# A change to a kernel

A Trainium2 kernel in Tile. Each change is traced through the code before it is run; then its result is given, and at the end why.

## The inputs

From the reference program:

~~~python
kernel_name = 'mk_conv_preact_d2_conv_nchw64_e1c7c7'
def setup_inputs(seed: int = 0):
    np.random.seed(seed)
    _w = jnp.asarray
    def _rec_inputs():
        import jax
        import jax.numpy as jnp
        _gk = jax.random.key(seed)
        x = -0.0006537 + 1.001 * jax.random.normal(jax.random.fold_in(_gk, 1), (4, 64, 96, 96), jnp.float32)
        return x
    x = _rec_inputs()
    def _L0_conv_setup():
        import jax, jax.numpy as jnp
        import numpy as np
        key = jax.random.key(seed)
        ks = jax.random.split(key, 10)
        B, C, H, W = (4, 64, 96, 96)
        C8 = C // 8
        R = C // 16
        s = 0.05
        return {'x': jax.random.normal(ks[0], (B, C, H, W), dtype=jnp.float32), 'wq': jax.random.normal(ks[1], (C8, C), dtype=jnp.float32) * s, 'bq': jnp.zeros((C8,), dtype=jnp.float32), 'wk': jax.random.normal(ks[2], (C8, C), dtype=jnp.float32) * s, 'bk': jnp.zeros((C8,), dtype=jnp.float32), 'wv': jax.random.normal(ks[3], (C, C), dtype=jnp.float32) * s, 'bv': jnp.zeros((C,), dtype=jnp.float32), 'ca_w1': jax.random.normal(ks[4], (R, C), dtype=jnp.float32) * s, 'ca_w2': jax.random.normal(ks[5], (C, R), dtype=jnp.float32) * s}
    _L0_conv_all = _L0_conv_setup()
    _L0_conv_in = {k: v for k, v in _L0_conv_all.items() if k in ('wq', 'bq', 'wk', 'bk', 'wv', 'bv', 'ca_w1', 'ca_w2', )}
    del _L0_conv_all
    def _L1_conv_setup():
        import jax, jax.numpy as jnp
        import numpy as np
        key = jax.random.key(seed)
        ks = jax.random.split(key, 5)
        B, C_in, C_out, H, W, k = (16, 64, 64, 256, 256, 16)
        scale = 1.0 / (C_in * C_out)
        return {'u': jax.random.normal(ks[0], (B, C_in, H, W), dtype=jnp.float32), 'W_pos_re': scale * jax.random.normal(ks[1], (C_in, C_out, k, k), dtype=jnp.float32), 'W_pos_im': scale * jax.random.normal(ks[2], (C_in, C_out, k, k), dtype=jnp.float32), 'W_neg_re': scale * jax.random.normal(ks[3], (C_in, C_out, k, k), dtype=jnp.float32), 'W_neg_im': scale * jax.random.normal(ks[4], (C_in, C_out, k, k), dtype=jnp.float32)}
    _L1_conv_all = _L1_conv_setup()
    _L1_conv_in = {k: v for k, v in _L1_conv_all.items() if k in ('W_pos_re', 'W_pos_im', 'W_neg_re', 'W_neg_im', )}
    del _L1_conv_all
    return {
        "x": x,
        "L0_conv_wq": _L0_conv_in["wq"],
        "L0_conv_bq": _L0_conv_in["bq"],
        "L0_conv_wk": _L0_conv_in["wk"],
        "L0_conv_bk": _L0_conv_in["bk"],
        "L0_conv_wv": _L0_conv_in["wv"],
        "L0_conv_bv": _L0_conv_in["bv"],
        "L0_conv_ca_w1": _L0_conv_in["ca_w1"],
        "L0_conv_ca_w2": _L0_conv_in["ca_w2"],
        "L1_conv_W_pos_re": _L1_conv_in["W_pos_re"],
        "L1_conv_W_pos_im": _L1_conv_in["W_pos_im"],
        "L1_conv_W_neg_re": _L1_conv_in["W_neg_re"],
        "L1_conv_W_neg_im": _L1_conv_in["W_neg_im"],
    }
~~~

## The kernel

This version passes the check below. Parts that the changes do not touch are left out, as marked.

~~~python
from contextlib import ExitStack
import concourse.bass as bass
import concourse.tile as tile
from concourse import mybir
from concourse._compat import with_exitstack
F32 = mybir.dt.float32
F32R = mybir.dt.float32r
AF = mybir.ActivationFunctionType
ALU = mybir.AluOpType
AX = mybir.AxisListType
PSUM = bass.MemoryType.PSUM
P = 128
B, C, H, W = 4, 64, 96, 96
N = H * W
NPAIR = B // 2
C8 = C // 8
R = C // 16
KW = 16
KH = 32
NB = 512
NBLK = N // NB
NCH = N // P
TILES = 2 * NCH
SIZE, HEAD = 7, 3
DIRECT = 7
AHEAD = 6 * SIZE
ALL = NPAIR * NBLK * TILES
ENGINES = {mybir.EngineType.PE, mybir.EngineType.Activation, mybir.EngineType.DVE}
LAG = 8
SIDE = 4
U = KH * KW * 4
UPAD = 4 * SIDE
STRIP = 8 * W
SQ = 32
NSQ = H // SQ
NSTRIP = N // STRIP
ADDED = (6, 8, 10)
GN_EPS = 1e-5
QK = 4 * C8
FIRST = {"wq": P, "wk": P, "wv": P + QK, "pav": P, "bq": 1, "bk": 1, "low": 2, "nhalf": 1,
         "bv": P, "bqk": QK}
SECOND = {"w1": 2 * R, "w2": P, "ident": P, "fw": 2 * KW, "fh": 4 * KH, "gh": 2 * H, "gw": 4 * W}
PLACE, _at = {}, 0
for _name, _n in {**FIRST, **SECOND}.items():
    PLACE[_name] = slice(_at, _at + _n)
    _at += _n
NCONST = _at
NFIRST = sum(FIRST.values())
NSLOT = 6
NLATE = 3 * NSQ * P
@with_exitstack
def tile_kernel(ctx: ExitStack, tc: tile.TileContext, x, cst, late, spec, out):
# ... lines 53 to 55 left out
    const = ctx.enter_context(tc.tile_pool(name="const", bufs=1))
    xpool = ctx.enter_context(tc.tile_pool(name="xpool", bufs=1))
    small = ctx.enter_context(tc.tile_pool(name="small", bufs=2))
    dram = ctx.enter_context(tc.tile_pool(name="dram", bufs=1, space=bass.MemoryType.DRAM))
    cs = const.tile([P, NCONST], F32, tag="cs", name="cs")
    xs = []
    for p in range(NPAIR):
        xt = xpool.tile([P, N], F32, tag=f"x{p}", name=f"x{p}")
# ... lines 64 to 71 left out
    vT = xpool.tile([P, NCH, P], F32, tag="vT", name="vT")
    def named(name, rows=P):
        return cs[:rows, PLACE[name]]
    pav, nhalf, low_sb, ident = named("pav"), named("nhalf"), named("low"), named("ident")
    turn = [0]
    def evacuate(dst, src):
        turn[0] ^= 1
        if turn[0]:
            nc.vector.tensor_copy(dst, src)
        else:
            nc.scalar.copy(dst, src)
    def group_stats(stats, bank, name):
        mv = small.tile([P, 2], F32, tag=f"mv_{name}", name=f"mv_{name}", bufs=1)
        mr = small.tile([P, 2], F32, tag=f"mr_{name}", name=f"mr_{name}")
        t = small.tile([P, 1], F32, tag="t", name=f"t_{name}")
        def first():
            nc.vector.bn_aggr(mv, stats.rearrange("p s k -> p (s k)"))
        def second():
            pm = bank(f"pm_{name}")
            nc.tensor.matmul(pm[:, 0:1], pav, mv[:, 0:1], start=True, stop=True)
            nc.vector.tensor_copy(mr[:, 0:1], pm[:, 0:1])
            d = small.tile([P, 1], F32, tag="d", name=f"d_{name}")
            nc.vector.tensor_tensor(d, mv[:, 0:1], mr[:, 0:1], ALU.subtract)
            nc.vector.scalar_tensor_tensor(t, d, d, mv[:, 1:2], ALU.mult, ALU.add)
        def third():
            pv = bank(f"pv_{name}")
            last = nc.tensor.matmul(pv[:, 0:1], pav, t, start=True, stop=True)
            ve = small.tile([P, 1], F32, tag="ve", name=f"ve_{name}")
            nc.vector.tensor_scalar(ve, pv[:, 0:1], GN_EPS, None, ALU.add)
            nc.gpsimd.tensor_tensor(mr[:, 1:2], ve, nhalf, ALU.pow)
            return last
        return mr, [first, second, third], mv
    def normalize(dst, src, mr):
        nc.vector.tensor_scalar(dst, src, mr[:, 0:1], mr[:, 1:2], ALU.subtract, ALU.mult)
    class Layer1:
        def __init__(self, p, gate, bank, move, queues):
            self.p, self.gate, self.bank, self.move, self.queues = p, gate, bank, move, queues
            self.vd = dram.tile([KH, 32, KW * C], F32, tag=f"vd{p}", name=f"vd_{p}")
            self.vt = None
        def combine(self, s, old):
            cols = bass.ts(s, STRIP)
            nc.vector.scalar_tensor_tensor(xs[self.p][:, cols], xs[self.p][:, cols], self.gate,
                                           old, ALU.mult, ALU.add)
        def spread(self, mr):
            p = self.p
            self.rs = small.tile([P, 3, 2], F32, tag="rs", name=f"rs_{p}")
# ... lines 118 to 124 left out
            m = small.tile([P, 2], F32, tag="m", name=f"m_{p}")
# ... lines 126 to 129 left out
        def constant_mode(self):
            for part in range(2):
                rows = bass.ts(part, C)
                at = self.ut[rows, 2 * part:2 * part + 2]
                nc.vector.tensor_tensor(at, at, self.rs[rows, 2, :], ALU.add)
# ... lines 135 to 176 left out
    class Hidden(Layer1):
        def __init__(self, p, gate, bank, move, work):
            super().__init__(p, gate, bank, move, (nc.sync,) * 3)
            self.work = work
            self.stats = small.tile([P, 2 * NSTRIP, 6], F32, tag="stats1", name=f"stats1_{p}")
            self.olds, self.xts, self.ah = {}, {}, None
            self.xd = dram.tile([NSTRIP, P, STRIP], F32, tag=f"xd{p}", name=f"xd_{p}")
            self.ad = dram.tile([H, 2 * KW, P], F32, tag=f"ad{p}", name=f"ad_{p}")
            self.zd = dram.tile([H, 2 * KW, 2, C], F32, tag=f"zd{p}", name=f"zd_{p}")
        def more_room(self):
            room = self.work.tile([P, 2 * KW * P], F32, tag="ah", name=f"room_{self.p}")
            rooms = [room[:, bass.ts(i, KW * C)] for i in range(4)]
            self.wts = (self.wts + rooms[:3]) * (KH // 8)
            self.place_of_vt = lambda: rooms[3]
        def fetch(self, s):
            p = self.p
            self.olds[s] = self.work.tile([P, STRIP], F32, tag="old", bufs=2, name=f"old_{p}_{s}")
            nc.sync.dma_start(self.olds[s], xf[bass.ts(p, P), bass.ts(s, STRIP)])
        def result(self, s, x1d):
            cols, old = bass.ts(s, STRIP), self.olds[s]
            if s + 1 < NSTRIP:
                self.fetch(s + 1)
            self.combine(s, old)
            nc.sync.dma_start(x1d[:, cols], xs[self.p][:, cols])
            nc.vector.transpose(old, xs[self.p][:, cols])
            nc.sync.dma_start(self.xd[s], old)
            for i in (2 * s, 2 * s + 1):
                nc.vector.bn_stats(self.stats[:, i, :], xs[self.p][:, bass.ts(i, STRIP // 2)])
        def turned(self, s):
            self.xts[s] = self.work.tile([W, STRIP // W * P], F32, tag="xT", bufs=2,
                                         name=f"xT_{self.p}_{s}")
            for n in range(NSQ):
                nc.sync.dma_start(
                    self.xts[s][bass.ts(n, SQ), :].rearrange("w (h k c) -> w h k c", k=4, c=SQ),
                    self.xd[s].rearrange("(k w) (h n c) -> n w h k c", k=4, n=NSQ, c=SQ)[n])
        def stats_steps(self):
            mr, steps, _ = group_stats(self.stats, self.bank, f"l1_{self.p}")
            return steps + [lambda: self.spread(mr)]
        def along_w(self, m):
# ... lines 216 to 220 left out
            ae = self.work.tile([P, NB], F32, tag="ae", bufs=2, name=f"ae_{self.p}_{m}")
            self.move(ae, pa)
            if self.ah is None:
                self.ah = self.work.tile([P, 2 * KW * P], F32, tag="ah", name=f"ah_{self.p}")
# ... lines 225 to 231 left out
        def along_h(self, b):
# ... lines 233 to 245 left out
            t = self.work.tile([P, NB], F32, tag="ae", bufs=2, name=f"t_{self.p}_{b}")
# ... lines 247 to 254 left out
        def weights(self, rows):
            for h in rows:
                nc.sync.dma_start(self.wts[h], spec[h])
        def back_h(self, e, half, b):
            first = e * KW + half * (KW // 2)
            ks, rows = slice(first, first + KW // 2), bass.ts(b, 2 * KH)
            pz = self.bank(f"pz_{self.p}_{b}_{e}_{half}")
            nc.tensor.matmul(pz[:H, :], named("gh")[rows, bass.ts(e, H)],
                             self.vt[rows, bass.ts(half, KW // 2 * C)], start=True, stop=True)
            zt = self.work.tile([P, NB], F32, tag="ae", bufs=2, name=f"zt_{self.p}_{b}_{first}")
            self.move(zt[:H, :], pz[:H, :])
            nc.sync.dma_start(self.zd[:, ks, b, :],
                                     zt[:H, :].rearrange("h (k o) -> h k o", o=C))
            if b == 1:
                for j in range(4):
                    nc.sync.dma_start(
                        self.z[32 * j + first:32 * j + first + KW // 2, :, :],
                        self.zd[j::4, ks, :, :].rearrange("h k b o -> k h (b o)"))
        def back_w(self, i, x1d):
            s = i // 2
            cols = bass.ts(s, STRIP)
            if i % 2 == 0:
                self.old = self.work.tile([P, STRIP], F32, tag="old", bufs=2,
                                          name=f"x1_{self.p}_{s}")
                nc.sync.dma_start(self.old, x1d[:, cols])
            py = self.bank(f"py_{self.p}_{i}")
            for b in range(2):
                nc.tensor.matmul(py[bass.ts(b, C), :4 * W], self.z[:, i, bass.ts(b, C)],
                                 named("gw"), start=True, stop=True)
            o = self.old[:, bass.ts(i % 2, 4 * W)]
            nc.vector.tensor_tensor(o, py[:, :4 * W], o, ALU.add)
            if i % 2:
                nc.sync.dma_start(outf[bass.ts(self.p, P), cols], self.old)
    with tc.tile_pool(name="work", bufs=1) as work, \
            tc.tile_pool(name="kv", bufs=1) as kvp, \
            tc.tile_pool(name="q", bufs=2) as qp, \
            tc.tile_pool(name="att", bufs=1) as attp, \
            tc.tile_pool(name="ps_s", bufs=1, space=PSUM) as ps_s:
        banks = ps_s.tile([P, 8, NB], F32, tag="banks", name="banks")
        spare = [0]
        at = attp.tile([P, 14, NB], F32, tag="at", name="at")
        kT = kvp.tile([P, NBLK, NB // 2], F32R, tag="kT", name="kT")
        split = [dram.tile([NBLK, QK, 3, NB], F32, tag=f"qk{p}", name=f"qk_{p}") for p in range(NPAIR)]
        def bank_a(name):
            return banks[:, spare[0], :]
        def halves(src, bias, name):
            shape = [P, src.shape[-1]]
            u = qp.tile(shape, F32, tag="turned", name=f"full_{name}")
            h = qp.tile(shape, F32R, tag="t", name=f"high_{name}", bufs=1)
            nc.vector.tensor_scalar(u, src, bias, None, ALU.add)
            nc.vector.tensor_copy(h, u)
            return u, h
        projected = [None]
        attended = [None]
        mark = [None]
        def low_or_high(dst, u, h, is_low):
            mark[0] = nc.vector.scalar_tensor_tensor(dst, h.bitcast(F32), is_low, u,
                                                     ALU.mult, ALU.add)
        def later(step):
            with tc.issue_after(mark[0].ins):
                step()
        def keys(p, s):
            pp = bank_a(f"pk_{p}_{s}")
            for e in range(2):
                cols = bass.ts(e, P // 2)
                projected[0] = nc.tensor.matmul(
                    pp[cols, :NB // 2], named("wk")[:, cols],
                    xs[p][:, bass.ts(2 * s + e, NB // 2)], start=True, stop=True)
            ku, kh = halves(pp[:, :NB // 2], named("bk"), f"k_{p}_{s}")
            low_or_high(kT[:, s, :], ku, kh, low_sb[:, 1:2])
        def values_of(p, s, width=P + QK):
            pp = banks[:, spare[0]:spare[0] + 2, :2 * width].rearrange(
                "p h (a m) -> p h a m", a=2)
            src = xs[p][:, bass.ts(s, NB)].rearrange("p (a m h) -> p a h m", a=2, h=2)
            for h in range(2):
                for a in range(2):
                    for e in range(2):
                        projected[0] = nc.tensor.matmul(
                            pp[bass.ts(e, P // 2), h, a, :], src[:, a, h, bass.ts(e, P // 2)],
                            named("wv")[:, :width], start=True, stop=True)
            def values():
                nc.vector.tensor_tensor(
                    vT[:, 4 * s:4 * s + 4, :].rearrange("p (h a) m -> p h a m", h=2),
                    pp[:, :, :, :P],
                    named("bv").unsqueeze(1).unsqueeze(1).to_broadcast([P, 2, 2, P]), ALU.add)
            if width == P:
                return values()
            u = qp.tile([P, 2, 2, QK], F32, tag="u", name=f"u_{p}_{s}", bufs=1)
            t = qp.tile([P, 3, 2, 2, QK], F32R, tag="t", name=f"t_{p}_{s}", bufs=1)
            nc.vector.tensor_tensor(
                u, pp[:, :, :, P:].rearrange("p h a m -> p a h m"),
                named("bqk").unsqueeze(1).unsqueeze(1).to_broadcast([P, 2, 2, QK]), ALU.add)
            values()
            of = u.rearrange("p a h (b t o) -> p t b (a h) o", b=2, t=2)
            pieces = [(of[:, 1, b].unsqueeze(3).to_broadcast([P, 4, C8, 2]),
                       t[:, b].rearrange("p a h (l o y) -> p l (a h) o y", l=2, y=2))
                      for b in range(2)]
            pieces += [(of[:, 0].rearrange("p b k o -> p k b o"),
                        t[:, 2].rearrange("p a h (b o l) -> p l (a h) b o", b=2, l=2))]
            for whole, to in pieces:
                nc.vector.tensor_copy(to[:, 0], whole)
                nc.vector.tensor_tensor(to[:, 1], whole, to[:, 0].bitcast(F32), ALU.subtract)
            turned = qp.tile([P, 3, 2, NB // 8], F32, tag="turned", name=f"turned_{p}_{s}")
            nc.vector.transpose(turned.rearrange("p k a (m h) -> p (k a) h m", h=2),
                                t.rearrange("p k a h m -> p (k a) h m").bitcast(F32))
            for g in range(4):
                nc.sync.dma_start(
                    split[p][s].rearrange("r k (a g m) -> g r (k a) m", a=2, g=4)[g],
                    turned[bass.ts(g, QK)].rearrange("r k a m -> r (k a) m"))
        def known_keys(p, s):
            for r in range(4):
                nc.gpsimd.dma_start(
                    kT[bass.ts(r, QK), s, :].bitcast(F32),
                    split[p][s][:, r % 2, bass.ts(r // 2, NB // 2)])
        def queries(p, n):
            q = qp.tile([P, NB], F32R, tag="q", name=f"q_{p}_{n}")
            for i in range(8):
                nc.sync.dma_start(
                    q[bass.ts(i, QK // 2), :].bitcast(F32),
                    split[p][n][bass.ts(i // 2 % 2, QK // 2), 2, :])
            return q
        def first_queries():
            pq = bank_a("pq_first")
            projected[0] = nc.tensor.matmul(pq, named("wq"), xs[0][:, :NB], start=True, stop=True)
            qu, qh = at[:, 12, :], at[:, 13, :].bitcast(F32R)
            nc.vector.tensor_scalar(qu, pq, named("bq"), None, ALU.add)
            nc.vector.tensor_copy(qh, qu)
            q = qp.tile([P, NB], F32R, tag="q", name="q_first")
            low_or_high(q, qu, qh, low_sb[:, 0:1])
            return q
        def energies(t):
            for i in range(total[t] - sizes[t], total[t]):
                r = 32 * (i % 4)
                nc.tensor.matmul(banks[:, bank_of(i), :],
                                 kT[r:r + 32, i % TILES // 8, :].rearrange(
                                     "r (m h) -> r h m", h=2)[:, i // 4 % 2],
                                 ask[i // TILES][r:r + 32, :], start=True, stop=True)
        def bank_of(i):
            return order[burst[i]][i - total[burst[i]] + sizes[burst[i]]]
        def parts(t):
            head = heads[t]
            for lo, part in ((0, order[t][:head]), (head, order[t][head:])):
                if part:
                    yield 7 * (t % 2) + lo, min(part), len(part)
        def place(i):
            of, bank, _ = next(p for p in parts(burst[i]) if p[1] <= bank_of(i) < p[1] + p[2])
            return of + bank_of(i) - bank
        def sigmoids(t):
            for of, bank, n in parts(t):
                nc.scalar.activation(at[:, of:of + n, :], banks[:, bank:bank + n, :], AF.Sigmoid)
        def values_times(t):
            h = done[t - 1] if t else 0
            while h < done[t]:
                n = 1 if h % 2 or h + 1 == done[t] else 2
                yield h // 2, slice(h % 2 * NB // 2, (h % 2 + n) * NB // 2)
                h += n
        def attend(items):
            for pair, cols in items:
                n, j = divmod(pair, NCH)
                acc = banks[:, 7 - n % 2 * 7, :]
                for b in range(2):
                    half = slice(b * C, (b + 1) * C)
                    attended[0] = nc.tensor.matmul(
                        acc[half, cols], vT[:, j, half], at[:, place(2 * pair + b), cols],
                        start=(j == 0), stop=(j == NCH - 1 and cols.stop == NB))
                if j == NCH - 1 and cols.stop == NB:
                    p, m = divmod(n, NBLK)
                    blk = xs[p][:, bass.ts(m, NB)]
                    nc.vector.scalar_tensor_tensor(blk, acc, 1.0, blk, ALU.mult, ALU.add,
                                                   accum_out=sums[p][:, m:m + 1])
                    mark[0] = nc.vector.tensor_reduce(maxs[p][:, m:m + 1], blk, AX.X, ALU.max)
        def stats_of(p):
            stats = small.tile([P, NBLK, 6], F32, tag="stats", name=f"stats0_{p}")
            mr, steps, mv = group_stats(stats, bank_a, f"l0_{p}")
            each = [lambda s=s: nc.vector.bn_stats(stats[:, s, :], xs[p][:, bass.ts(s, NB)])
                    for s in range(NBLK)]
            norm = [lambda s=s: normalize(xs[p][:, bass.ts(s, NB)], xs[p][:, bass.ts(s, NB)], mr)
                    for s in range(NBLK)]
            return each + steps, norm, mv
        sums = [small.tile([P, NBLK], F32, tag=f"sums{p}", name=f"sums_{p}") for p in range(2)]
        maxs = [small.tile([P, NBLK], F32, tag=f"maxs{p}", name=f"maxs_{p}") for p in range(2)]
        def after(p):
            f = small.tile([P, 2], F32, tag="f", name=f"f_{p}")
            hid = small.tile([2 * R, 2], F32, tag="hid", name=f"hid_{p}")
            gate = small.tile([P, 1], F32, tag="gate", name=f"gate_{p}")
            def means():
                tot = small.tile([P, 1], F32, tag="tot", name=f"tot_{p}")
                nc.vector.tensor_reduce(tot, sums[p], AX.X, ALU.add)
                nc.vector.tensor_scalar(f[:, 0:1], tot, 1.0 / N, None, ALU.mult)
                nc.vector.tensor_reduce(f[:, 1:2], maxs[p], AX.X, ALU.max)
            def hidden():
                ph = bank_a(f"ph_{p}")
                nc.tensor.matmul(ph[:2 * R, 0:2], named("w1"), f, start=True, stop=True)
                nc.vector.tensor_scalar(hid, ph[:2 * R, 0:2], 0.0, None, ALU.max)
            def gates():
                pg = bank_a(f"pg_{p}")
                projected[0] = nc.tensor.matmul(pg[:, 0:2], named("w2", 2 * R), hid,
                                                start=True, stop=True)
                gsum = small.tile([P, 1], F32, tag="gsum", name=f"gsum_{p}")
                nc.vector.tensor_reduce(gsum, pg[:, 0:2], AX.X, ALU.add)
                nc.scalar.activation(gate, gsum, AF.Sigmoid)
            return gate, [means, hidden, gates], f
        def warm(s, n=NB):
            return nc.tensor.matmul(banks[:, 7, :n], xs[0][:, s * NB:s * NB + P], xs[0][:, s * NB:s * NB + n],
                                    start=True, stop=True)
        each, norm0, _ = stats_of(0)
        for s, step in enumerate(each):
            last = step()
            if s < NBLK:
                warm(s, NB // 2)
        with tc.issue_after(last.ins):
            warm(NBLK - 3)
        def warm_behind():
            with tc.issue_after(projected[0].ins):
                warm(NBLK - 1, NB // 2)
        norm0[0]()
        norm0[1]()
        spare[0] = 2
        keys(0, 0)
        warm_behind()
        spare[0] = 3
        q = first_queries()
        warm_behind()
        spare[0] = 0
        values_of(0, 0, P)
        warm_behind()
        together, alone, ends = {}, {}, {}
        def end(t, step):
            ends.setdefault(t, []).append(step)
        chain, ready, started = [], [0], [0]
        def follow(own, step, wait=1, since=0):
            chain.append((own, step, wait, since))
        early = []
        def fetch():
            held = xpool.tile([P, N], F32, tag="x0", name="w_early")
            early.extend(held[:, bass.ts(i, KW * C)] for i in range(9))
            for i, w in enumerate(early):
                nc.gpsimd.dma_start(w, spec[NSLOT + i])
        def second_layer(first):
            gate, steps, _ = after(0)
            end(first + 1, steps[0])
            for step in steps[1:]:
                follow(True, step, 2)
            l1 = Hidden(0, gate, bank_a, lambda dst, src: nc.vector.tensor_copy(dst, src), work)
            x1d = dram.tile([P, N], F32, tag="x1", name="x1d")
            end(first + 3, lambda: l1.fetch(0))
            for s in range(NSTRIP):
                end(first + 7 + 6 * s, lambda s=s: l1.result(s, x1d))
                end(first + 9 + 6 * s, lambda s=s: l1.turned(s))
            for m in range(H // 16):
                follow(True, lambda m=m: l1.along_w(m), 1, 22 + 12 * m)
            stats = l1.stats_steps()
            follow(None, stats[0])
            for step in stats[1:]:
                follow(True, step, 2)
            def workspace():
                ws = xpool.tile([P, N], F32, tag="x0", name="ws")
                l1.ut = ws[:, :U + UPAD]
                rows = [ws[:, U + UPAD + KW * C * i:U + UPAD + KW * C * (i + 1)]
                        for i in range(6)]
                l1.wts = rows[:5]
                l1.vms = [rows[5]] * (KH // 4)
                l1.z = ws[:, U + UPAD:U + UPAD + 3072].rearrange("q (h m) -> q h m", m=P)
                l1.weights(range(5))
            def more_room():
                l1.more_room()
                l1.weights(range(5, 8))
                l1.constant_mode()
            def mixing(q, half):
                l1.mix(q, half)
                if half and q + 2 < KH // 4:
                    l1.weights(range(4 * q + 8, 4 * q + 12))
            follow(None, workspace)
            for b in range(2):
                follow(True, lambda b=b: l1.along_h(b), 2)
            follow(None, more_room)
            for q in range(KH // 4):
                for half in range(2):
                    follow(True, lambda q=q, half=half: mixing(q, half), 2)
            for i in range(8):
                follow(True, lambda i=i: l1.back_h(i // 4, i // 2 % 2, i % 2), 2 if i else 7)
            for i in range(H // 4):
                follow(False, lambda i=i: l1.back_w(i, x1d), 2 if i else 9)
            follow(None, fetch, 30)
        each, norm1, mv1 = stats_of(1)
        again = vT.rearrange("p j m -> p (j m)")
        kept = [TILES * (NPAIR * NBLK - 1) + 2 * (STRIP // P) * (s + 1) for s in range(NSTRIP)]
        ask, asked, known, valued, normal, renewed, again_at = {0: q}, 1, 2, 2, 3, 0, 0
        heads = [HEAD]
        sizes, total, order, done, block, edges = [5], [5], [list(range(2, 7))], [], [], set()
        way = 1
        together[-1] = [None]
        while len(done) < len(sizes):
            t, was = len(done), done[-1] if done else 0
            n = max(1, -(-was // TILES))
            edge = TILES * n
            crossing = edge < min(ALL, total[t] - 1)
            block.append(n if crossing else n - 1)
            if crossing:
                edges.add(t)
                for i in range(4):
                    if n >= 10 and 4 * (n - 10) + i < NBLK:
                        end(t + 2 + i, norm1[4 * (n - 10) + i])
                    if 4 * (n - 1) + i <= NBLK:
                        end(t + 2 + i, each[4 * (n - 1) + i])
                if n in (6, 7):
                    alone[t + 3] = each[NBLK + n - 5]
                if n == NBLK:
                    second_layer(t)
                    ready[0] = started[0] = t
            elif total[t] < ALL:
                steps = together.setdefault(t, [])
                if known < DIRECT and known <= (total[t] + 2 * SIZE - 1) // 8:
                    steps.append((1, lambda s=known: keys(0, s)))
                    known += 1
                while (valued < min(NBLK, (total[t] + 4 * SIZE - 1) // 8 + 1)
                       and sum(n for n, _ in steps) <= 2):
                    steps.append((2, lambda s=valued: values_of(0, s)))
                    if valued >= DIRECT:
                        end(t, lambda s=valued: known_keys(0, s))
                    valued += 1
                while normal < min(NBLK, valued + 2):
                    end(t, norm0[normal])
                    normal += 1
                if renewed < NBLK and was >= TILES * (NBLK - 1) + 8 * (renewed + 1):
                    steps.append((2, lambda s=renewed: values_of(1, s)))
                    end(t, lambda s=renewed: known_keys(1, s))
                    renewed += 1
                if asked < NPAIR * NBLK and total[t] + AHEAD >= TILES * asked:
                    end(t, lambda n=asked: ask.update({n: queries(n // NBLK, n % NBLK)}))
                    asked += 1
                while chain and not steps and t not in alone:
                    own, step, wait, since = chain[0]
                    if t < max(ready[0] + wait, started[0] + since):
                        break
                    if own:
                        alone[t] = step
                    elif own is None:
                        end(t, step)
                    else:
                        steps.append((1, step))
                    ready[0] = t
                    chain.pop(0)
            if total[t] == ALL:
                done.append(ALL)
                break
            few = crossing or t in alone
            free = range(1, 7) if few else range(7) if block[t] % 2 == 0 else range(1, 8)
            if crossing:
                way = 1 if n % 2 else -1
            elif together.get(t - 1):
                way = -way
            heads.append(max(HEAD, sum(size for size, _ in together.get(t, ()))))
            order.append(list(free)[::way][:ALL - total[t]])
            sizes.append(len(order[-1]))
            total.append(total[t] + sizes[-1])
            to = was + sizes[-1]
            if to > total[t] - to % 2:
                to = max(total[-1] - LAG, min(to, total[t] - total[t] % 2))
            done.append(max(edge + 2, to) if crossing else min(edge, to))
            while again_at < NSTRIP and done[t] >= kept[again_at]:
                end(t, lambda s=again_at: nc.sync.dma_start(
                    again[:, bass.ts(s, STRIP)], xf[bass.ts(1, P), bass.ts(s, STRIP)]))
                again_at += 1
        T = len(sizes)
        for s in range(again_at, NSTRIP):
            end(T - 1, lambda s=s: nc.sync.dma_start(
                again[:, bass.ts(s, STRIP)], xf[bass.ts(1, P), bass.ts(s, STRIP)]))
        burst = [t for t, size in enumerate(sizes) for _ in range(size)]
        assert not chain and renewed == NBLK and asked == NPAIR * NBLK
        energies(0)
        sigmoids(0)
        later(norm0[2])
        spare[0] = 7
        keys(0, 1)
        spare[0] = 0
        values_of(0, 1)
        with tc.manual_schedule(engines=ENGINES):
            put_off = []
            for t in range(T):
                if t + 1 < T:
                    energies(t + 1)
                if t in alone:
                    spare[0] = block[t] % 2 * 7
                    alone[t]()
                items = list(values_times(t))
                old = sum(1 for pair, _ in items if t and 2 * pair < total[t - 1])
                attend(items[:old])
                if t + 1 < T:
                    sigmoids(t + 1)
                at_work = next((i for i in range(old, len(items)) if sum(
                    c.stop - c.start for _, c in items[:i]) >= (heads[min(t + 1, T - 1)] + 1) * NB // 2), len(items))
                attend(items[old:at_work])
                i = 0
                for size, step in together.get(t, ()):
                    spare[0] = min(order[t + 1][i:i + size])
                    i += size
                    step()
                attend(items[at_work:])
                put_off += ends.get(t, [])
                if t + 1 not in edges:
                    for step in put_off:
                        step()
                    put_off = []
        spare[0] = 7
        gate, steps, f = after(1)
        with tc.issue_after(attended[0].ins):
            for n in (NB, NB // 2):
                nc.tensor.matmul(banks[:, 3, :n], cs[:, :P], cs[:, :n], start=True, stop=True)
        for step in steps:
            step()
    with tc.tile_pool(name="tail", bufs=1, reuse_waits="tile") as tail, \
            ExitStack() as banks:
        def psum(name, bufs=1):
            return banks.enter_context(
                tc.tile_pool(name=name, bufs=bufs, space=PSUM, reuse_waits="tile"))
        def place_of(tag, name):
            return tail.tile([P, KW * C], F32, tag=tag, name=name)
        def weight(tag, h):
            wts[h] = place_of(tag, f"w_{h}")
            nc.gpsimd.dma_start(wts[h], spec[h])
        wts = {NSLOT + i: w for i, w in enumerate(early)}
        for h in range(NSLOT - 4):
            weight(f"w{h}", h)
        lc = tail.tile([P, NLATE], F32, tag="late", name="lc")
        nc.gpsimd.dma_start(lc, late)
        fw = lc[:, :NSQ * P]
        fh = lc[:, NSQ * P:3 * NSQ * P].rearrange("q (s m) -> q s m", s=2)
        w_mid = tail.tile([P, 4 * KW * C], F32, tag="z", name="w_mid")
        for i in range(4):
            wts[NSLOT - 4 + i] = w_mid[:, bass.ts(i, KW * C)]
            nc.gpsimd.dma_start(wts[NSLOT - 4 + i], spec[NSLOT - 4 + i])
        def occupy(n, behind, pool):
            pd = pool.tile([P, NB], F32, tag="idle", name=f"idle_{behind.ins.name}")
            with tc.issue_after(behind.ins):
                for _ in range(n):
                    nc.tensor.matmul(pd, cs[:, :P], cs[:, :NB], start=True, stop=True)
        small_bank = psum("ps_m")
        l1 = Layer1(1, gate, lambda name: small_bank.tile([P, NB], F32, tag="m", name=name),
                    evacuate, (nc.sync, nc.gpsimd, nc.scalar))
        l1.wts = wts
        occupy(4, projected[0], small_bank)
# ... lines 697 to 699 left out
        less = small.tile([P, 1], F32, tag="less", name="less")
        nc.vector.tensor_scalar(less, mv[:, 0:1], -1.0, None, ALU.mult)
        squares = small.tile([P, NSTRIP], F32, tag="squares", name="squares")
        pa_bank, pu_bank = psum("ps_w"), psum("ps_u")
        pu = [pu_bank.tile([P, NB], F32, tag=f"u{b}", name=f"pu_{b}") for b in range(2)]
# ... lines 705 to 709 left out
        for s in range(NSTRIP):
# ... lines 711 to 718 left out
            if i == 0:
                pa = pa_bank.tile([P, 2 * NB], F32, tag="a", name=f"pa_{n}", bufs=2)
# ... lines 721 to 740 left out
        var = small.tile([P, 1], F32, tag="var", name="var")
# ... lines 742 to 756 left out
        l1.ut = tail.tile([P, U + UPAD], F32, tag="u", name="u_1")
# ... lines 758 to 773 left out
        l1.vms = [tail.tile([P, KW * C], F32, tag="vm", bufs=4, name=f"vm_{q}")
# ... lines 775 to 777 left out
        l1.bank = lambda name: mix_bank.tile([P, NB], F32, tag="v", name=name, bufs=7)
# ... lines 779 to 785 left out
        pz = [[pz_bank.tile([P, NB], F32, tag=f"z{b}{i}", name=f"pz_{b}_{i}") for i in range(4)]
# ... lines 787 to 795 left out
        z = tail.tile([P, P, SQ], F32, tag="z", name="z_1")
# ... lines 797 to 803 left out
        HG = 4
        rows_of = x1.rearrange("q (j g m) -> q g j m", j=NSQ, m=HG * W)
        for g in range(SQ // HG):
            py = py_bank.tile([P, NSQ, NB], F32, tag="y", name=f"py_{g}")
# ... lines 808 to 817 left out
def _constants(l0):
    import numpy as np
    kh = np.r_[0:KH // 2, H - KH // 2:H]
# ... lines 821 to 828 left out
    def put(name, what, rows=slice(0, P)):
        a[rows, PLACE[name]] = what
    for name, w, bias in (("wq", "wq", "bq"), ("wk", "wk", "bk")):
# ... lines 832 to 846 left out
    put("bv", np.tile(l0["bv"], 2)[None, :])
# ... lines 848 to 854 left out
    put("gh", np.tile(np.concatenate(gh, 1), (2, 1)))
# ... lines 856 to 858 left out
    for c, s in ((ch, sh), (sh, -ch)):
        for n in range(NSQ):
            rows = slice(n * SQ, (n + 1) * SQ)
            m = np.concatenate([np.kron(np.eye(2), c[rows]), np.kron(np.eye(2), s[rows])], 1)
            b.append(np.tile(m, (2, 1)))
    return a, np.concatenate(b, 1).astype(np.float32)
def kernel(**inputs):
# ... lines 866 to 881 left out
    for name, a in sent.items():
        arrays[f"in_{name}_dram"] = np.ascontiguousarray(a)
        args.append(nc.dram_tensor(f"in_{name}_dram", a.shape, mybir.dt.from_np(a.dtype),
                                   kind="ExternalInput").ap())
    args.append(nc.dram_tensor("out_0_dram", (B, C, H, W), F32, kind="ExternalOutput").ap())
# ... lines 887 to 891 left out
~~~

## The check

Each version is built for the chip and then run in the instruction-level simulator with its race detector on. The run must end, and the outputs must be finite and agree with the reference within bounds. A version can fail by a data race, a semaphore race, a deadlock, NaN or inf, wrong values, a read of memory that it has not written, or a refusal by the build. The simulator fills memory that was never written with NaN and refuses most reads of bytes that still belong to an earlier tile. Tile gives a tile its slot at its first write; tiles of one tag take their slots in the order in which the code first writes them, while other ready work may be reordered; a deadlock over slots is found when the kernel is built.

## Change 1, to the kernel above

~~~diff
--- before.py
+++ after.py
@@ -21,7 +21,7 @@
 NBLK = N // NB
 NCH = N // P
 TILES = 2 * NCH
-SIZE, HEAD = 7, 3
+SIZE, HEAD = 7, 4
 DIRECT = 7
 AHEAD = 6 * SIZE
 ALL = NPAIR * NBLK * TILES
@@ -293,17 +293,10 @@
         banks = ps_s.tile([P, 8, NB], F32, tag="banks", name="banks")
         spare = [0]
         at = attp.tile([P, 14, NB], F32, tag="at", name="at")
-        kT = kvp.tile([P, NBLK, NB // 2], F32R, tag="kT", name="kT")
+        kT = kvp.tile([P, NBLK, 2, P], F32R, tag="kT", name="kT")
         split = [dram.tile([NBLK, QK, 3, NB], F32, tag=f"qk{p}", name=f"qk_{p}") for p in range(NPAIR)]
         def bank_a(name):
             return banks[:, spare[0], :]
-        def halves(src, bias, name):
-            shape = [P, src.shape[-1]]
-            u = qp.tile(shape, F32, tag="turned", name=f"full_{name}")
-            h = qp.tile(shape, F32R, tag="t", name=f"high_{name}", bufs=1)
-            nc.vector.tensor_scalar(u, src, bias, None, ALU.add)
-            nc.vector.tensor_copy(h, u)
-            return u, h
         projected = [None]
         attended = [None]
         mark = [None]
@@ -320,8 +313,16 @@
                 projected[0] = nc.tensor.matmul(
                     pp[cols, :NB // 2], named("wk")[:, cols],
                     xs[p][:, bass.ts(2 * s + e, NB // 2)], start=True, stop=True)
-            ku, kh = halves(pp[:, :NB // 2], named("bk"), f"k_{p}_{s}")
-            low_or_high(kT[:, s, :], ku, kh, low_sb[:, 1:2])
+            shape = [P, NB // 2]
+            u = qp.tile(shape, F32, tag="turned", name=f"full_k_{p}_{s}")
+            nc.vector.tensor_scalar(u.rearrange("p (h m) -> p m h", h=2),
+                                    pp[:, :NB // 2].rearrange("p (m h) -> p m h", h=2),
+                                    named("bk"), None, ALU.add)
+            def rest():
+                h = qp.tile(shape, F32R, tag="t", name=f"high_k_{p}_{s}", bufs=1)
+                nc.vector.tensor_copy(h, u)
+                low_or_high(kT[:, s, :, :].rearrange("p h m -> p (h m)"), u, h, low_sb[:, 1:2])
+            return rest
         def values_of(p, s, width=P + QK):
             pp = banks[:, spare[0]:spare[0] + 2, :2 * width].rearrange(
                 "p h (a m) -> p h a m", a=2)
@@ -338,34 +339,39 @@
                     pp[:, :, :, :P],
                     named("bv").unsqueeze(1).unsqueeze(1).to_broadcast([P, 2, 2, P]), ALU.add)
             if width == P:
-                return values()
+                values()
+                return None
             u = qp.tile([P, 2, 2, QK], F32, tag="u", name=f"u_{p}_{s}", bufs=1)
-            t = qp.tile([P, 3, 2, 2, QK], F32R, tag="t", name=f"t_{p}_{s}", bufs=1)
             nc.vector.tensor_tensor(
                 u, pp[:, :, :, P:].rearrange("p h a m -> p a h m"),
                 named("bqk").unsqueeze(1).unsqueeze(1).to_broadcast([P, 2, 2, QK]), ALU.add)
             values()
-            of = u.rearrange("p a h (b t o) -> p t b (a h) o", b=2, t=2)
-            pieces = [(of[:, 1, b].unsqueeze(3).to_broadcast([P, 4, C8, 2]),
-                       t[:, b].rearrange("p a h (l o y) -> p l (a h) o y", l=2, y=2))
-                      for b in range(2)]
-            pieces += [(of[:, 0].rearrange("p b k o -> p k b o"),
-                        t[:, 2].rearrange("p a h (b o l) -> p l (a h) b o", b=2, l=2))]
-            for whole, to in pieces:
-                nc.vector.tensor_copy(to[:, 0], whole)
-                nc.vector.tensor_tensor(to[:, 1], whole, to[:, 0].bitcast(F32), ALU.subtract)
-            turned = qp.tile([P, 3, 2, NB // 8], F32, tag="turned", name=f"turned_{p}_{s}")
-            nc.vector.transpose(turned.rearrange("p k a (m h) -> p (k a) h m", h=2),
-                                t.rearrange("p k a h m -> p (k a) h m").bitcast(F32))
-            for g in range(4):
-                nc.sync.dma_start(
-                    split[p][s].rearrange("r k (a g m) -> g r (k a) m", a=2, g=4)[g],
-                    turned[bass.ts(g, QK)].rearrange("r k a m -> r (k a) m"))
+            def rest():
+                t = qp.tile([P, 3, 2, 2, QK], F32R, tag="t", name=f"t_{p}_{s}", bufs=1)
+                of = u.rearrange("p a h (b t o) -> p t b (a h) o", b=2, t=2)
+                pieces = [(of[:, 1, b].unsqueeze(3).to_broadcast([P, 4, C8, 2]),
+                           t[:, b].rearrange("p a h (l o y) -> p l (a h) o y", l=2, y=2))
+                          for b in range(2)]
+                pieces += [(of[:, 0].rearrange("p b k o -> p k b o"),
+                            t[:, 2].rearrange("p a h (b o l) -> p l (a h) b o", b=2, l=2))]
+                for whole, to in pieces:
+                    nc.vector.tensor_copy(to[:, 0], whole)
+                    nc.vector.tensor_tensor(to[:, 1], whole, to[:, 0].bitcast(F32), ALU.subtract)
+                turned = qp.tile([P, 3, 2, NB // 8], F32, tag="turned", name=f"turned_{p}_{s}")
+                nc.vector.transpose(turned.rearrange("p k a (m h) -> p (k a) h m", h=2),
+                                    t.rearrange("p k a h m -> p (k a) h m").bitcast(F32))
+                for g in range(4):
+                    nc.sync.dma_start(
+                        split[p][s].rearrange("r k (a g m) -> g r (k a) m", a=2, g=4)[g],
+                        turned[bass.ts(g, QK)].rearrange("r k a m -> r (k a) m"))
+            return rest
         def known_keys(p, s):
+            come = work.tile([P, STRIP], F32, tag="old", bufs=2, name=f"come_{p}_{s}")[:, :NB // 2]
             for r in range(4):
-                nc.gpsimd.dma_start(
-                    kT[bass.ts(r, QK), s, :].bitcast(F32),
-                    split[p][s][:, r % 2, bass.ts(r // 2, NB // 2)])
+                nc.gpsimd.dma_start(come[bass.ts(r, QK), :],
+                                    split[p][s][:, r % 2, bass.ts(r // 2, NB // 2)])
+            return lambda: nc.vector.tensor_copy(
+                kT[:, s, :, :], come.rearrange("p (m h) -> p h m", h=2))
         def queries(p, n):
             q = qp.tile([P, NB], F32R, tag="q", name=f"q_{p}_{n}")
             for i in range(8):
@@ -386,8 +392,7 @@
             for i in range(total[t] - sizes[t], total[t]):
                 r = 32 * (i % 4)
                 nc.tensor.matmul(banks[:, bank_of(i), :],
-                                 kT[r:r + 32, i % TILES // 8, :].rearrange(
-                                     "r (m h) -> r h m", h=2)[:, i // 4 % 2],
+                                 kT[r:r + 32, i % TILES // 8, i // 4 % 2, :],
                                  ask[i // TILES][r:r + 32, :], start=True, stop=True)
         def bank_of(i):
             return order[burst[i]][i - total[burst[i]] + sizes[burst[i]]]
@@ -470,7 +475,7 @@
         norm0[0]()
         norm0[1]()
         spare[0] = 2
-        keys(0, 0)
+        keys(0, 0)()
         warm_behind()
         spare[0] = 3
         q = first_queries()
@@ -481,6 +486,10 @@
         together, alone, ends = {}, {}, {}
         def end(t, step):
             ends.setdefault(t, []).append(step)
+        def arrive(t, p, s):
+            come = []
+            end(t, lambda: come.append(known_keys(p, s)))
+            end(t + 3, lambda: come[0]())
         chain, ready, started = [], [0], [0]
         def follow(own, step, wait=1, since=0):
             chain.append((own, step, wait, since))
@@ -541,9 +550,20 @@
         kept = [TILES * (NPAIR * NBLK - 1) + 2 * (STRIP // P) * (s + 1) for s in range(NSTRIP)]
         ask, asked, known, valued, normal, renewed, again_at = {0: q}, 1, 2, 2, 3, 0, 0
         heads = [HEAD]
-        sizes, total, order, done, block, edges = [5], [5], [list(range(2, 7))], [], [], set()
+        sizes, total, order, done, block, edges = [5], [5], [[4, 5, 6, 3, 2]], [], [], set()
         way = 1
-        together[-1] = [None]
+        def bank_order(few, odd, n):
+            if way < 0:
+                odd = not odd
+            if few:
+                a = [4, 5, 6, 3, 2, 1]
+            elif not odd:
+                a = [4, 5, 6, 3, 2, 1, 0]
+            elif 0 < n < HEAD:
+                a = [5, 6, 7, 4, 3, 2, 1]
+            else:
+                a = [4, 5, 6, 7, 3, 2, 1]
+            return a if way > 0 else [7 - bank for bank in a]
         while len(done) < len(sizes):
             t, was = len(done), done[-1] if done else 0
             n = max(1, -(-was // TILES))
@@ -571,14 +591,14 @@
                        and sum(n for n, _ in steps) <= 2):
                     steps.append((2, lambda s=valued: values_of(0, s)))
                     if valued >= DIRECT:
-                        end(t, lambda s=valued: known_keys(0, s))
+                        arrive(t, 0, valued)
                     valued += 1
                 while normal < min(NBLK, valued + 2):
                     end(t, norm0[normal])
                     normal += 1
                 if renewed < NBLK and was >= TILES * (NBLK - 1) + 8 * (renewed + 1):
                     steps.append((2, lambda s=renewed: values_of(1, s)))
-                    end(t, lambda s=renewed: known_keys(1, s))
+                    arrive(t, 1, renewed)
                     renewed += 1
                 if asked < NPAIR * NBLK and total[t] + AHEAD >= TILES * asked:
                     end(t, lambda n=asked: ask.update({n: queries(n // NBLK, n % NBLK)}))
@@ -599,13 +619,11 @@
                 done.append(ALL)
                 break
             few = crossing or t in alone
-            free = range(1, 7) if few else range(7) if block[t] % 2 == 0 else range(1, 8)
-            if crossing:
-                way = 1 if n % 2 else -1
-            elif together.get(t - 1):
+            if together.get(t - 1):
                 way = -way
-            heads.append(max(HEAD, sum(size for size, _ in together.get(t, ()))))
-            order.append(list(free)[::way][:ALL - total[t]])
+            beside = sum(size for size, _ in together.get(t, ()))
+            heads.append(HEAD - 1 if 0 < beside < HEAD else HEAD)
+            order.append(bank_order(few, block[t] % 2, beside)[:ALL - total[t]])
             sizes.append(len(order[-1]))
             total.append(total[t] + sizes[-1])
             to = was + sizes[-1]
@@ -626,9 +644,9 @@
         sigmoids(0)
         later(norm0[2])
         spare[0] = 7
-        keys(0, 1)
+        keys(0, 1)()
         spare[0] = 0
-        values_of(0, 1)
+        values_of(0, 1)()
         with tc.manual_schedule(engines=ENGINES):
             put_off = []
             for t in range(T):
@@ -645,12 +663,16 @@
                 at_work = next((i for i in range(old, len(items)) if sum(
                     c.stop - c.start for _, c in items[:i]) >= (heads[min(t + 1, T - 1)] + 1) * NB // 2), len(items))
                 attend(items[old:at_work])
-                i = 0
+                i, put_by = 0, []
                 for size, step in together.get(t, ()):
+                    if size == 2 and i > 1:
+                        put_by.pop(0)()
                     spare[0] = min(order[t + 1][i:i + size])
                     i += size
+                    put_by += [step() or (lambda: None)]
+                attend(items[at_work:])
+                for step in put_by:
                     step()
-                attend(items[at_work:])
                 put_off += ends.get(t, [])
                 if t + 1 not in edges:
                     for step in put_off:
~~~

### Trace

1. The diff in order.
- `HEAD` 3 to 4: `heads`, `parts`, `place`, `at_work`, and the slots of `at`.
- `kT` becomes `[P, NBLK, 2, P]`, the same bytes with the h half outermost.
- `halves` is folded into `keys`. `keys` and `values_of` return a `rest` that holds the work not reading PSUM (tags "t", "turned", "u").
- `known_keys` loads into `come` (pool `work`, tag "old", bufs=2) and returns a DVE copy into `kT`.
- `energies` reads `kT[r:r + 32, i % TILES // 8, i // 4 % 2, :]`.
- `arrive` puts the load at `end(t)` and the copy at `end(t + 3)`.
- `bank_order` replaces `free`/`way` slicing. The first order is `[4,5,6,3,2]`, and `together[-1]` is gone.
- The prologue calls `keys(...)()` and `values_of(0, 1)()`. The loop collects `put_by` and runs it after the last `attend`.

2. Do the two parts of each order form bank runs, as `min(part), len(part)` needs?
- Burst 0: head 4 gives {3,4,5,6} and {2}.
- Not odd: {4,5,6,3} and {2,1,0}; with head 3, {4,5,6} and {3,2,1,0}.
- Odd: {4,5,6,7} and {3,2,1}; with 0<n<4, {5,6,7} and {4,3,2,1}.
- Few: {4,5,6,3} and {2,1}.
- Mirrored by `7 - bank`, all remain runs. Truncated prefixes at the end, such as {4,5} or {4,5,6}, are runs too.

3. Does an order touch the accumulator bank `7 - n % 2 * 7`? For an even block the accumulator is 7. With way>0 the list is 0..6. With way<0 `odd` flips, and [4,5,6,7,3,2,1] mirrors to [3,2,1,0,4,5,6], again 0..6. For an odd block, way<0 gives [3,2,1,4,5,6,7]. The few lists stay in 1..6. The accumulator is spared.

4. Bank pairs for `values_of`. Sizes [1,2] take order[1:3]: [5,6] or [6,7], or mirrored [2,1] or [1,0], all adjacent. Sizes [2,2] take order[2:4], which for the not-odd list is [6,3], so `min` gives 3 and the banks are 3 and 4. Bank 4 was part of the first step. That step's only PSUM readers, the `u` add and `values()`, precede the second step's matmuls in code, and Tile orders the write after those reads. `sigmoids(t + 1)` has already read 3..6. An added wait, not a wrong result.

5. Slots with the deferred rests. "u" has one buffer. With [2,2], `if size == 2 and i > 1: put_by.pop(0)()` runs the first rest, the last reader of `u`, before the next `u` is written. With [1,2], "turned" holds the keys' `u`, and its rest runs before the second "turned" is written. "t" with bufs=1 is allocated inside each rest in turn. No cycle appears. `step() or (lambda: None)` covers `back_w`, which returns None.

6. Layout of `kT`. `keys` writes u as "(h m)" from pp as "(m h)", so u[h*128+m] = pp[2m+h]. The old read took h of "(m h)", the same elements. `known_keys` copies "p (m h) -> p h m", shape [P,2,128] on both sides. The source pieces were already written as F32R, so a second rounding changes nothing. An SBUF to SBUF DVE copy is legal.

7. Tag "old" has two slots. Loads come nearly every burst with a lag of 3, so about three `come` tiles want two slots. The third load waits for the first copy. That copy needs its own load and not the third, and no DVE instruction before it in code waits for the third load. It closes as a delay.

8. Is each copy into `kT[:, s]` in the code before the first matmul that reads it? Constants: N=9216, NBLK=18, NCH=72, TILES=144. Burst 0 has 5 tiles and later ones 7, so total[t] = 5 + 7t in the first block: 5, 12, 19, 26, 33, 40, 47, 54, 61. The planner starts with known=2, valued=2.
- t=0, total 5: keys 2 (2 <= 18//8), values 2. valued=3.
- t=1, total 12: keys 3, values 3.
- t=2, total 19: keys 4, values 4. valued=5.
- t=3, total 26: keys 5 needs 39//8=4, so no; values 5 and then 6 (limit 53//8+1=7). valued=7.
- t=4, total 33: keys 5; values 7 (limit 60//8+1=8). As 7 >= DIRECT, `arrive(4, 0, 7)`.

Could values 7 come sooner? At t=3 the limit is 7, and 7<7 is false. So t=4 is exact.

9. Following s=7. The load is in ends[4] and the copy in ends[7]. In the loop, iteration 7 begins with `energies(t + 1)`, which is `energies(8)`; ends[7] runs at the bottom through `put_off += ends.get(t, [])`. Burst 8 covers i from 54 to 60. For i=56, `i % TILES // 8` is 7, r=0 and h=0, so the matmul reads `kT[0:32, 7, 0, :]`. Tiles 57 to 60 read block 7 as well.

10. Does anything else write `kT[:, 7]` earlier? `keys` stops at `known < DIRECT`, so blocks 0 to 6 only. `known_keys(0, 7)` used to write `kT` directly at the end of iteration 4; now it writes only `come`. The sole writer is the copy at the bottom of iteration 7. Tile takes dependencies from the trace order, so the copy becomes a later write that waits for this read. The PE is also in `manual_schedule`, so the matmul keeps its place. The read before the write is built in on every schedule.

11. In general, values s is planned when total[t] + 27 >= 8s, and the copy lies behind `energies(t + 4)`, which reaches total[t] + 28 - 1 >= 8s. At full size, every block on this schedule from 7 on misses by at least one tile. For s=8: t=5, total 40, copy at the end of 8; `energies(9)` covers 61..67 and reads i=64. The same fault.

12. What the bytes hold. `kT` is the first tile in its pool, and the printed code shows no tile released before it, so block 7 was never written and holds the NaN fill. The matmul puts NaN into a PSUM bank, the sigmoid spreads it into `at`, and `attend` adds it into `acc` and `xs[0]`.

13. Pair 1. `arrive(t, 1, s)` happens when was >= 2448 + 8(s+1), and the first use is at i = 2592 + 8s, over 100 tiles later. Old readers of that block are earlier in the code. No fault there. `fetch(0)` of the second layer at first+3 follows the copy of block 16; block 17's is at first+4, and two slots suffice.

14. Weighing. Bank orders, slots and layout hold. The certain fault is the lag of 3 in `arrive`: `energies(8)` reads `kT` block 7 before its only write, with NaN entering the scores. A report as a read of never-written memory is the second possibility; the expected form is NaN on the way.

Verdict before the run: it produces NaN or inf (chance of passing: 3 in 100).

### Result

The version read memory that it had not written, or went out of bounds.

~~~text
RuntimeError: Attempt to read data for sbuf tensor kT_107 (id: 11) accessed memory that's uninitialized
~~~

## Trying a fix

Step 9 found this fault: `kT_107` (id: 11) is `kT`, read uninitialized by `energies(8)`. The repair must put each copy before that read. `end(t + 2, ...)` does so with the staging tile and the early load kept; only the lag in `arrive` is wrong.

~~~diff
--- before.py
+++ after.py
@@ -490,5 +490,5 @@
             come = []
             end(t, lambda: come.append(known_keys(p, s)))
-            end(t + 3, lambda: come[0]())
+            end(t + 2, lambda: come[0]())
         chain, ready, started = [], [0], [0]
         def follow(own, step, wait=1, since=0):
~~~

For blocks 7 to 17 of pair 0 the first reading burst is always t + 4, issued in iteration t + 3; the copy now ends iteration t + 2. The first edge, burst 21, delays none of them. Each copy also precedes the load queued at the same end, so two `old` slots suffice. The margin is a single iteration, and the new bank orders have not yet run past block 7, so a second hidden fault is the main risk. Chance of passing: 86 in 100.

The patched version passed the check.

The pass confirms that a lag of 2 puts each copy before its reading burst; no chip ran it. The patch cures the fault and keeps the rest, giving up one burst between load and copy. One forecast clause is too wide: "Each copy also precedes the load queued at the same end". At `first + 3`, `fetch(0)` is queued before block 16's copy and waits for its slot. By the code that is a delay.

## Why change 1 failed

Rule, from the code: a write must be traced before the read that needs it, because Tile makes a later write only wait for that read. Before the change, the DMAs of `known_keys` wrote `kT` itself at the end of the planning iteration, three iterations ahead of the first read.

A chip would be harmed (not run): the code makes the matmul read whatever the bytes held before the copy that should fill them.

The trace in hindsight. The cause was found, but the form named first was wrong. Steps 8 to 11 decided it, and their numbers hold.

Step 14 is false in "the expected form is NaN on the way": the simulator refused the uninitialised read itself, the form that step ranked second. Step 12's spread of NaN was not reached.

Step 13 is false in "at first+3 follows the copy of block 16" and in "block 17's is at first+4". With 17 crossings and two `alone` bursts before it, total[373] = 5 + 7 * 373 - 19 = 2597, so `first` is 373. At t=372 `was` is 2582, below the 2584 that block 16 needs, and the crossing plans nothing. Blocks 16 and 17 are planned at first+1 and first+2. In the failing version their copies stand at first+4 and first+5, so `fetch(0)` at first+3 would wait for a slot until the copy of block 16: by the code a delay, not a deadlock.

Step 4 is false in "An added wait": the only [2,2] is at t=3, where `way` is -1 and `order[4]` is [3,2,1,0,4,5,6]. Its steps take banks 2 and 3, then 0 and 1, so the [6,3] case does not arise. "The sole writer" in step 10 and "its only write" in step 14 hold for pair 0 alone, because pair 1 writes block 7 again later; the fault is the same.

The patched version keeps the bank orders, deferred rests, `kT` layout and two-slot `come`, so they passed the simulator there, with the copy lag at 2.

To carry over. When a write moves to a later burst, as when a direct load becomes a load plus a copy, compute for every affected block the burst that issues the write and the burst that first reads it, including which comes first inside one iteration.
